# A change to a kernel

A Trainium2 kernel in raw Bass. Each change is traced through the code before it is run; then its result is given, and at the end why.

## The inputs

From the reference program:

~~~python
kernel_name = 'mk_macaron_d1_jaxref_r8_72c62c'
~~~

The reference program's inputs, by name, type and shape:

~~~text
L0_attn_x: float32 [4, 512, 256]
L0_attn_wq_codes: float32 [256, 2048]
L0_attn_wq_scales: float32 [8, 2048]
L0_attn_bq: float32 [2048]
L0_attn_wk_codes: float32 [256, 2048]
L0_attn_wk_scales: float32 [8, 2048]
L0_attn_bk: float32 [2048]
L0_attn_wv_codes: float32 [256, 2048]
L0_attn_wv_scales: float32 [8, 2048]
L0_attn_bv: float32 [2048]
L0_attn_wo_codes: float32 [2048, 256]
L0_attn_wo_scales: float32 [64, 256]
L0_attn_bo: float32 [256]
L0_ffn_router_w: float32 [16, 256]
L0_ffn_gate_w: float32 [16, 256, 128]
L0_ffn_up_w: float32 [16, 256, 128]
L0_ffn_down_w: float32 [16, 128, 256]
L0_ffn_shared_gate_w: float32 [256, 256]
L0_ffn_shared_up_w: float32 [256, 256]
L0_ffn_shared_down_w: float32 [256, 256]
~~~

## The kernel

This version passes the check below. Parts that the changes do not touch are left out, as marked.

~~~python
from contextlib import ExitStack
import concourse.bass as bass
from concourse import mybir
P = 128
F32 = mybir.dt.float32
F32R = mybir.dt.float32r
BF16 = mybir.dt.bfloat16
I32 = mybir.dt.int32
U32 = mybir.dt.uint32
ALU = mybir.AluOpType
ACT = mybir.ActivationFunctionType
AX_X = mybir.AxisListType.X
SP_ENGINE = mybir.EngineType.SP
PE_ENGINE = mybir.EngineType.PE
B, S, D = 4, 512, 256
NTOK = B * S
NT = NTOK // P
KT = D // P
H, HD = 16, 128
QB = S // P
NE, TOPK, FE, FS = 16, 2, 128, 256
HG = 4
# ... lines 23 to 26 left out
REGION = NTOK + P
SPARE = NE * REGION
XROWS = SPARE + P
ROW = D + 1
NR = 48
NPAIR = NR // 2
W_SH = KT * 2 * FS + (FS // P) * D
W_EX = KT * 2 * FE + D
CH = W_EX
# ... lines 36 to 46 stand in the diff
C_POW = C_I + NR
C_N = C_POW + 6
# ... lines 49 to 54 left out
O_PM = Y_WORDS
O_RAW = O_PM + QB * S
WORK = O_RAW + STAGES * CH
def wait(eng, sem, value):
    if value > 0:
        eng.wait_ge(sem, value)
class Carver:
    def __init__(self, tensor, start=0):
        self.t, self.at = tensor, start
    def cut(self, words):
        a = self.t[:, self.at:self.at + words]
        self.at += words
        return a
class Steps:
    def __init__(self, eng, sem):
        self.eng, self.sem, self.n = eng, sem, 0
    def did(self, ins):
        ins.then_inc(self.sem, 1)
        self.n += 1
    def settle(self):
        self.eng.wait_ge(self.sem, self.n)
    def link(self, ins):
        self.did(ins)
        self.settle()
class Views:
    pass
SEMAPHORES = (
    "cst_in rw_in rw tri pads b_in bo_in bo bias w_hi w_lo e_in dv av pool_steps "
# ... lines 83 to 90 stand in the diff
    "wprep q k v s t o y q_hi q_lo k_hi k_lo v_hi v_lo max exp rsum norm norm_act t_hi t_lo o_hi o_lo y_add"
).split()
def build(nc, t):
    with ExitStack() as ctx:
        def sb(name, shape, dt=F32):
            return ctx.enter_context(nc.sbuf_tensor(name, shape, dt))
        m = Views()
        m.X = sb("X", [P, NT, D])
        R = sb("R", [P, R_WORDS], F32R)
        work = sb("work", [P, WORK])
# ... lines 101 to 104 left out
        m.target = sb("target", [P, TOPK, NT], I32)
# ... lines 106 to 110 left out
        m.rstd = sb("rstd", [P, 2, NT])
        m.rw = sb("rw", [P, KT, 2, NE], F32R)
# ... lines 113 to 119 left out
        m.pos = sb("pos", [P, TOPK, NT], I32)
        m.tab = sb("tab", [1, 6, NE])
        m.frow = sb("frow", [1, NE], I32)
        m.toff = sb("toff", [1, NR], I32)
        m.words = sb("words", [1, NR // 6], I32)
        m.bias = sb("bias", [P, 3, H])
# ... lines 126 to 128 left out
        m.bank = [ctx.enter_context(nc.psum_tensor(f"bank{i}", [P, 512], F32)) for i in range(8)]
        m.xs_dram = [nc.dram_tensor(f"xs_dram{f}", (XROWS, ROW), F32, kind="Internal").ap() for f in range(2)]
        m.y_dram = nc.dram_tensor("y_dram", (TOPK * NTOK, D), F32, kind="Internal").ap()
        m.w_dram = nc.dram_tensor("w_dram", (NE, P, 2 * W_EX), F32, kind="Internal").ap()
        m.xT = R[:, O_XT:O_SH].rearrange("p (l k n) -> p l k n", l=2, k=KT)
# ... lines 134 to 136 left out
        m.hT = c.cut(2 * 2 * S).rearrange("p (j l n) -> p j l n", j=2, l=2)
# ... lines 138 to 145 left out
        m.kT = c.cut(2 * S).rearrange("p (l n) -> p l n", l=2)
        m.PT = c.cut(2 * QB * S).rearrange("p (l b n) -> p l b n", l=2, b=QB)
        m.oT = c.cut(2 * S).rearrange("p (l n) -> p l n", l=2)
        assert c.at <= R_WORDS
        Yw = work[:, 0:Y_WORDS]
        m.rows = Yw.rearrange("p (t d) -> p t d", t=NT)
        m.yb = Yw[:, 0:TOPK * QB * D].rearrange("p (b k t d) -> p b k t d", b=1, k=TOPK, t=QB)
        m.y1 = m.PT.rearrange("p l b n -> p (l b n)")[:, 0:TOPK * QB * D].bitcast(F32)\
            .rearrange("p (k t d) -> p k t d", k=TOPK, t=QB)
        m.yx = R[:, O_Z:O_Z + B * TOPK * QB * D].bitcast(F32).rearrange("p (b k t d) -> p b k t d", b=B, k=TOPK, t=QB)
        m.xna = Yw[:, TOPK * QB * D:2 * TOPK * QB * D].rearrange("p (b t d) -> p b t d", b=2, t=QB)
# ... lines 157 to 159 left out
        Pw = work[:, O_PM:O_RAW]
        m.Pm = Pw.rearrange("p (q n) -> p q n", q=QB)
        m.tri_one = Pw[:, 0:2 * P]
        c = Carver(Pw, 2 * P)
        m.ind = c.cut(NR // 2 * NE)[0:1].rearrange("p (t e) -> p t e", e=NE)
# ... lines 165 to 178 stand in the diff
            s[name] = ctx.enter_context(nc.semaphore(name if len(name) > 2 else f"a_{name}"))
            return s[name]
        for name in SEMAPHORES:
            sem(name)
# ... lines 183 to 189 stand in the diff
        @block.sync
        def _(sp):
            sync_program(nc, sp, t, m, s)
        @block.gpsimd
        def _(pool):
            pool_program(nc, pool, m, s)
        @block.scalar
        def _(act):
            act_program(nc, act, m, s)
        @block.vector
        def _(dve):
            dve_program(nc, dve, m, s)
        @block.tensor
# ... lines 203 to 209 stand in the diff
    return [m.We[:, c - SH_CHUNKS, l, :] for l in range(2)]
def shared_banks(f, step):
    return (6, 0) if f == 0 and step < EARLY[0] else (0, 6)
def batch_of(u):
    return (u // HG) % B
def group_of(u):
    return u // (HG * B)
START = {1: ("V", 4), 2: ("V", 5), 3: ("V", 6), 4: ("V", 7), 6: ("V", 8), 7: ("V", 9), 8: ("V", 11),
# ... lines 218 to 228 left out
def sync_program(nc, sp, t, m, s):
# ... lines 230 to 232 left out
    def chunk(c):
        wait(sp, s["w_lo"], c - STAGES + 1)
        sp.dma_start(m.stg[:, c % STAGES, :], t["ffn_w"][:, c * CH:(c + 1) * CH]).then_inc(m.staged[c % STAGES], 16)
# ... lines 236 to 238 left out
    sp.dma_start(m.rwT[:], t["router"].rearrange("p (k e) -> p k e", k=KT)).then_inc(s["rw_in"], 16)
    x_load(2)
    sp.dma_start(m.tri_one, t["tri_one"]).then_inc(s["cst_in"], 16)
    sp.dma_start(m.target[:], t["target"].rearrange("p (k t) -> p k t", k=TOPK)).then_inc(s["cst_in"], 16)
    chunk(0)
    x_load(3)
# ... lines 245 to 265 stand in the diff
        for i0 in range(0, NR, 8):
# ... lines 267 to 289 stand in the diff
        sp.dma_start(m.raw[:, 0, b, :], t["codes"][n]).then_inc(m.raw_in[b], 16)
        for k in range(4):
            sp.dma_start(m.raw[32 * k:32 * k + 32, 1, b, :], t["scales"][n:n + 1, k, :].broadcast_to([32, PART]))\
                .then_inc(m.raw_in[b], 16)
    def presplit(e):
        wait(sp, s["pre_mul"], 2 * (e - 1))
        sp.dma_start(m.pre_raw[:, e % 2, :], t["ffn_w"][:, W_SH + e * W_EX:W_SH + (e + 1) * W_EX])\
            .then_inc(s["pre_in"], 16)
# ... lines 298 to 311 stand in the diff
    y_loads(0, 0)
# ... lines 313 to 322 left out
    sp.wait_ge(s["xta"], KT * B)
    sp.dma_start(m.bo, t["bo"].broadcast_to([P, D])).then_inc(s["bo_in"], 16)
    first = 0
    for g, to in ((1, FIRST_PRE), (2, SECOND_PRE), (3, NE)):
        for e in range(first, to):
            presplit(e)
            presplit_out(e)
# ... lines 330 to 335 stand in the diff
    sp.wait_ge(s["v"], 48)
# ... lines 337 to 349 left out
    for e in (5, 6, 7, 12, 13, 14, 15):
# ... lines 351 to 360 stand in the diff
    for b in range(B):
        out_v = t["out"][b * S:(b + 1) * S, :].rearrange("(p t) d -> p t d", p=P)
        for h in range(2):
            sp.wait_ge(s["comb1"], 2 * b + h + 1)
            n = QB * b + 2 * h
# ... lines 366 to 412 stand in the diff
    st = Steps(pool, s["pool_steps"])
    pool.wait_ge(s["b_in"], 16)
    st.link(nc.gpsimd.tensor_scalar(m.bias[:, 0, :], m.bias[:, 0, :], SM_SCALE, None, ALU.mult))
    nc.gpsimd.memset(m.tab[:, 5, 0:1], 0.0).then_inc(s["bias"], 1)
    pool.wait_ge(s["r_dn"], NPAIR)
    values = [("v", i) for i in range(HG)]
    others = [(a, i) for i in range(HG) for a in "qko"]
    def weights(g, kinds):
        for kind, hh in kinds:
# ... lines 422 to 427 left out
            if kind == "v":
                wait(pool, s["v"], 16 * g - 16)
                hi, lo = (m.Wv[:, g % 2, l, :, hh * HD:(hh + 1) * HD] for l in range(2))
                src = codes.rearrange("p (k n) -> p k n", k=KT)
            else:
                hi, lo = (m.Wh[:, hh, "qko".index(kind), l, :] for l in range(2))
# ... lines 434 to 438 left out
    def presplit(e):
# ... lines 440 to 442 left out
        hi, lo = (m.pre_w[:, l, :].bitcast(F32R) for l in range(2))
# ... lines 444 to 464 left out
    def normalize(q):
        pool.wait_ge(s["rstd1"], q + 1)
        for i in range(QB * q, QB * q + QB):
            nc.gpsimd.tensor_scalar(m.rows[:, i, 0:D], m.X[:, i, :], m.mv[:, i, 0:1], m.rstd[:, 0, i:i + 1],
                                    ALU.subtract, ALU.mult).then_inc(s["xn_pool1"], 1)
        pool.wait_ge(s["xn_pool1"], QB * (q + 1))
    rank = m.rk_sb.rearrange("p (t e) -> p t e", e=NE).unsqueeze(1).broadcast_to([P, TOPK, QB, NE])
    def positions(q):
        g, hot = nc.gpsimd, m.hot[:, q % 2]
        pool.wait_ge(s["rk_sb"], q + 1)
        st.link(g.tensor_tensor(hot, hot, rank, ALU.mult))
        for n in (8, 4, 2, 1):
            st.link(g.tensor_tensor(hot[:, :, :, 0:n], hot[:, :, :, 0:n], hot[:, :, :, n:2 * n], ALU.add))
        g.tensor_copy(m.pos[:, :, QB * q:QB * q + QB], hot[:, :, :, 0]).then_inc(s["posp"], 1)
# ... lines 479 to 486 stand in the diff
    scatter(1, 3)
    results(1)
def act_program(nc, act, m, s):
    X, bank = m.X, m.bank
    lnact = [0]
    def rstd(ph, q):
# ... lines 493 to 497 left out
        nc.scalar.activation(ln[:, 2, :], ln[:, 1, :], ACT.Exp, scale=-0.5).then_inc(s["lnact"], 1)
        lnact[0] += 1
    def normalize(ph, q, dst, tiles):
        act.wait_ge(s[f"rstd{ph}"], q + 1)
        for i in tiles:
# ... lines 503 to 508 stand in the diff
    rows_of = lambda q: m.rows[:, QB * q:QB * q + QB, :]
    split = iter(range(NCHUNK))
    def split_hi(count):
        for _, c in zip(range(count), split):
            act.wait_ge(m.staged[c % STAGES], 16 * (c // STAGES + 1))
            nc.scalar.activation(chunk_place(m, c)[0], m.stg[:, c % STAGES, :], ACT.Copy).then_inc(s["w_hi"], 1)
    def shared(f, k):
        act.wait_ge(s["gu"], 2 * QB * f + k + 1)
        wait(act, s["h_lo"], 2 * QB * f + k - 1)
        nc.scalar.activation(m.sg[:, k % 2, :], bank[4 + k % 2][:], ACT.Silu).then_inc(s["silu"], 1)
    def shared_hi(f, k):
        act.wait_ge(s["h"], 2 * QB * f + k + 1)
        wait(act, s["dn"], 2 * QB * f + 2 * (k // 2))
        nc.scalar.activation(m.hT[:, k % 2, 0, :], m.sg[:, k % 2, :], ACT.Copy).then_inc(s["h_hi"], 1)
    def tiles(f):
        for p in range(-1, NPAIR + 2):
            if p + 1 < NPAIR:
                b = (p + 1) % 2
                act.wait_ge(s["r_xt"], NPAIR * f + p + 2)
                wait(act, s["r_gu"], NPAIR * f + p)
                nc.scalar.activation(m.xsT[:, b, 0].rearrange("p j n -> p (j n)"), bank[b][:], ACT.Copy)\
                    .then_inc(s["r_xhi"], 1)
# ... lines 531 to 541 stand in the diff
                wait(act, s["r_dn"], NPAIR * f + p - 2)
# ... lines 543 to 553 stand in the diff
    def xt_his(ph, q, bk):
        for kt in range(KT):
# ... lines 556 to 560 left out
    nc.scalar.activation(m.rw[:, :, 0, :], m.rwT[:], ACT.Copy).then_inc(s["rw"], 1)
    xt_his(0, 0, 0)
    rstd(0, 1)
# ... lines 564 to 575 stand in the diff
        shared(0, k)
        shared_hi(0, k)
# ... lines 578 to 580 left out
    for k in range(2 * EARLY[0], 2 * QB - 1):
# ... lines 582 to 591 stand in the diff
        act.wait_ge(s["v"], n + 1)
        wait(act, s["o"], 4 * (n // 4) - 4)
        nc.scalar.activation(m.V[:, n // 4 % 2, 0, n % 4, :], bank[bk][:], ACT.Copy).then_inc(s["v_hi"], 1)
    def qk_hi(bk, dst, name, u, which):
        h = HG * group_of(u) + u % HG
        act.wait_ge(s[name], u + 1)
        wait(act, s["s"], 4 * u)
        nc.scalar.activation(dst[:, 0, :], bank[bk][:], ACT.Identity, bias=m.bias[:, which, h:h + 1],
                             scale=1.0).then_inc(s[f"{name}_hi"], 1)
    def exp_(u, qb):
        act.wait_ge(s["max"], 4 * u + (qb + 1))
        wait(act, s["t"], 4 * u)
# ... lines 604 to 609 left out
    def t_hi(u, kb):
        act.wait_ge(s["t"], 4 * u + (kb + 1))
        wait(act, s["o"], u)
        nc.scalar.activation(m.PT[:, 0, kb, :], bank[4 + kb % 2][:], ACT.Copy).then_inc(s["t_hi"], 1)
# ... lines 614 to 617 left out
        elif kind in ("Ta", "T1"):
# ... lines 619 to 653 left out
    for u in range(UNITS):
# ... lines 655 to 682 left out
        wait(act, s["y"], u)
        h = HG * group_of(u) + u % HG
        nc.scalar.activation(m.oT[:, 0, :], bank[1][:], ACT.Identity, bias=m.bias[:, 2, h:h + 1],
                             scale=1.0).then_inc(s["o_hi"], 1)
        if u in STATS_END:
            rstd(*STATS_END[u])
# ... lines 689 to 694 stand in the diff
    choice_weights(1)
    shared_hi(1, 1)
# ... lines 697 to 703 left out
def dve_program(nc, dve, m, s):
    X, bank = m.X, m.bank
    v_ = nc.vector
    st = Steps(dve, s["dv"])
# ... lines 708 to 718 left out
    def rstd(ph, q):
        ve, r0, a, b = (m.ln[:, q % 2, i, :] for i in (0, 2, 3, 4))
        tiles = slice(QB * q, QB * q + QB)
# ... lines 722 to 724 left out
        st.link(v_.scalar_tensor_tensor(out=a, in0=ve, scalar=-0.5, in1=r0, op0=ALU.mult, op1=ALU.mult))
        st.link(v_.tensor_tensor(b, a, r0, ALU.mult))
        st.link(v_.scalar_tensor_tensor(out=m.rstd[:, 0, tiles], in0=b, scalar=1.5, in1=r0, op0=ALU.add, op1=ALU.mult))
        v_.scalar_tensor_tensor(out=m.rstd[:, 1, tiles], in0=m.mv[:, tiles, 0], scalar=-1.0,
                                in1=m.rstd[:, 0, tiles], op0=ALU.mult, op1=ALU.mult).then_inc(s[f"rstd{ph}"], 1)
    def normalize(ph, q, dst, tiles):
        for i in tiles:
            n = QB * q + i
            v_.tensor_scalar(dst[:, i, 0:D], X[:, n, :], m.mv[:, n, 0:1], m.rstd[:, 0, n:n + 1],
                             ALU.subtract, ALU.mult).then_inc(s[f"xn_dve{ph}"], 1)
    def xt_lo(ph, q, kt, bk):
# ... lines 736 to 740 left out
    def split_lo(count):
        for _, c in zip(range(count), split):
            hi, lo = chunk_place(m, c)
            dve.wait_ge(s["w_hi"], c + 1)
            v_.tensor_tensor(lo, m.stg[:, c % STAGES, :], hi.bitcast(F32), ALU.subtract).then_inc(s["w_lo"], 1)
    iota = m.iota.unsqueeze(1).unsqueeze(1).broadcast_to([P, TOPK, QB, NE])
    def choose(f, q, L):
# ... lines 748 to 752 left out
        if f == 1 and q >= 2:
            dve.wait_ge(s["posp"], q - 1)
# ... lines 755 to 767 left out
    def positions(f, q, rank):
        hot = m.hot[:, q % 2]
        dve.wait_ge(s[f"rank{f}"], q + 1)
        st.link(v_.tensor_tensor(hot, hot, rank.unsqueeze(1).broadcast_to([P, TOPK, QB, NE]), ALU.mult))
        with nc.allow_low_precision(reason="whole numbers below 2 ** 24"):
# ... lines 773 to 782 stand in the diff
                                 c1[:, C_J:C_J + NE].unsqueeze(1).broadcast_to([1, NE, NE]), ALU.is_gt))
        st.link(v_.reduce_sum(tiles_e, sq, AX_X))
        st.link(v_.tensor_tensor(sq, tiles_e.unsqueeze(1).broadcast_to([1, NE, NE]),
                                 c1[:, C_LT:C_LT + NE * NE].rearrange("p (a b) -> p a b", a=NE), ALU.mult))
        st.link(v_.reduce_sum(base, sq, AX_X))
        st.link(v_.tensor_tensor(cum, tiles_e, base, ALU.add))
        st.link(v_.tensor_scalar(gap, tiles_e, float(-P), float(REGION), ALU.mult, ALU.add))
    def tables(f):
        te, off = m.te[:, 0, :], m.te[:, 1, :]
        n = NR // 2
        for i in range(2):
            part = slice(i * n, (i + 1) * n)
            tiles_i = c1[:, C_I + i * n:C_I + (i + 1) * n].unsqueeze(2).broadcast_to([1, n, NE])
            st.link(v_.tensor_tensor(m.ind[:], cum.unsqueeze(1).broadcast_to([1, n, NE]), tiles_i, ALU.is_le))
            st.link(v_.reduce_sum(te[:, part], m.ind[:], AX_X))
            st.link(v_.tensor_tensor(m.ind[:], m.ind[:], gap.unsqueeze(1).broadcast_to([1, n, NE]), ALU.mult))
            st.link(v_.reduce_sum(off[:, part], m.ind[:], AX_X))
        st.link(v_.scalar_tensor_tensor(out=off, in0=c1[:, C_I:C_I + NR], scalar=float(P), in1=off,
                                        op0=ALU.mult, op1=ALU.add))
        v_.tensor_scalar(m.toff[:], off, float(SPARE), None, ALU.min).then_inc(s[f"toff{f}"], 1)
        st.link(v_.tensor_scalar(te, te, float(NE - 1), None, ALU.min))
        six = te.rearrange("p (j c) -> p j c", c=6)
        pw = c1[:, C_POW:C_POW + 6].unsqueeze(1).broadcast_to([1, NR // 6, 6])
        st.link(v_.tensor_tensor(six, six, pw, ALU.mult))
        with nc.allow_low_precision(reason="whole numbers below 2 ** 24"):
            v_.reduce_sum(m.words[:], six, AX_X).then_inc(s[f"words{f}"], 1)
    def choice_weights(f):
# ... lines 810 to 812 left out
        st.link(v_.reciprocal(m.wt[:, 0, :], a))
        st.link(v_.tensor_tensor(m.wt[:, 1, :], m.wt[:, 0, :], e2, ALU.mult))
    def shared_h(f, k):
        j = k % 2
        dve.wait_ge(s["silu"], 2 * QB * f + k + 1)
        v_.tensor_tensor(m.sg[:, j, :], bank[shared_banks(f, k // 2)[0] + j][:], m.sg[:, j, :], ALU.mult).then_inc(s["h"], 1)
        dve.wait_ge(s["h_hi"], 2 * QB * f + k + 1)
        v_.tensor_tensor(m.hT[:, j, 1, :], m.sg[:, j, :], m.hT[:, j, 0, :].bitcast(F32), ALU.subtract)\
            .then_inc(s["h_lo"], 1)
    def shared_add(f, step):
        for i in range(2):
            dve.wait_ge(s["dn"], 2 * QB * f + 2 * step + i + 1)
            x2 = X[:, QB * step + 2 * i:QB * step + 2 * i + 2, :].rearrange("p t d -> p (t d)")
            v_.scalar_tensor_tensor(out=x2, in0=bank[shared_banks(f, step)[1] + i][:], scalar=0.5, in1=x2, op0=ALU.mult, op1=ALU.add)\
                .then_inc(s["x_add"], 1)
    def tiles(f):
        for p in range(-1, NPAIR + 1):
            if p + 1 < NPAIR:
                b = (p + 1) % 2
                dve.wait_ge(s["r_xhi"], NPAIR * f + p + 2)
                v_.tensor_tensor(m.xsT[:, b, 1].rearrange("p j n -> p (j n)"), bank[b][:],
                                 m.xsT[:, b, 0].rearrange("p j n -> p (j n)").bitcast(F32), ALU.subtract)\
                    .then_inc(s["r_xlo"], 1)
# ... lines 836 to 846 stand in the diff
                v_.tensor_tensor(m.hrT[:, b, 1, :], bank[4 + b][:, 0:2 * P], m.hrT[:, b, 0, :].bitcast(F32),
                                 ALU.subtract).then_inc(s["r_hlo"], 1)
    y_of = lambda b: m.y1 if b == 1 else m.yb[:, 0]
    def combine_half(b, k):
# ... lines 851 to 854 left out
        for i in range(QB):
            n = QB * b + i
            ins = v_.scalar_tensor_tensor(out=X[:, n, :], in0=y_of(b)[:, k, i, :], scalar=m.wt[:, k, n:n + 1],
# ... lines 858 to 866 left out
        for kt in range(KT):
# ... lines 868 to 870 left out
    K0 = te3(bank[3][:, 0:QB * NE])
    CNT = bank[2][0:1, 2 * QB * NE:2 * QB * NE + NE]
# ... lines 873 to 881 left out
    v_.tensor_tensor(m.rw[:, :, 1, :], m.rwT[:], m.rw[:, :, 0, :].bitcast(F32), ALU.subtract).then_inc(s["rw"], 1)
# ... lines 883 to 906 left out
    positions(0, 2, K0)
    xt_lo("0", 3, 1, 1)
# ... lines 909 to 944 stand in the diff
    def v_lo(n, bk=0):
# ... lines 946 to 952 left out
        v_.scalar_tensor_tensor(out=dst[:, 1, :], in0=bank[bk][:], scalar=m.bias[:, which, h:h + 1],
                                in1=dst[:, 0, :].bitcast(F32), op0=ALU.add, op1=ALU.subtract)\
            .then_inc(s[f"{name}_lo"], 1)
    def max_(u, qb):
        dve.wait_ge(s["s"], 4 * u + (qb + 1))
        wait(dve, s["exp"], 4 * u + qb - 3)
        v_.reduce_max(m.mx[:, qb:qb + 1], bank[2 + qb % 2][:], AX_X, negate=True).then_inc(s["max"], 1)
    def rsum(u, qb):
        dve.wait_ge(s["exp"], 4 * u + (qb + 1))
        wait(dve, s["norm_act"], 2 * u)
        v_.reciprocal(m.ri[:, qb:qb + 1], m.sm[:, qb:qb + 1]).then_inc(s["rsum"], 1)
    def norm(u, qb):
        dve.wait_ge(s["rsum"], 4 * u + (qb + 1))
        v_.tensor_scalar(m.Pm[:, qb, :], m.Pm[:, qb, :], m.ri[:, qb:qb + 1], None, ALU.mult).then_inc(s["norm"], 1)
# ... lines 967 to 970 left out
    def y_add(it):
# ... lines 972 to 975 left out
        for i in range(2):
            x2 = X[:, QB * b + 2 * i:QB * b + 2 * i + 2, :].rearrange("p t d -> p (t d)")
            ins = v_.tensor_tensor(x2, bank[6 + i][:], x2, ALU.add)
# ... lines 979 to 985 left out
        elif kind in ("Ta", "T1"):
# ... lines 987 to 1033 left out
    for u in range(UNITS):
# ... lines 1035 to 1063 left out
        if u in STATS_END:
            ph, q = STATS_END[u]
# ... lines 1066 to 1076 stand in the diff
    xt_los("1", 3, 2)
# ... lines 1078 to 1084 stand in the diff
    choice_weights(1)
    shared_add(1, 0)
    for step in range(1, EARLY[1]):
# ... lines 1088 to 1091 left out
    def combine(b):
        dve.wait_ge(m.y_in[b], 64)
        dve.wait_ge(s["x_add"], 2 * QB + 2 * (b + 1))
        for k in range(TOPK):
            for i in range(QB):
                n = QB * b + i
                ins = v_.scalar_tensor_tensor(out=X[:, n, :], in0=m.yx[:, b, k, i, :], scalar=m.wt[:, k, n:n + 1],
# ... lines 1099 to 1111 left out
    for step in range(EARLY[1], QB - 1):
# ... lines 1113 to 1119 left out
def product(nc, out, pairs, first=True):
# ... lines 1121 to 1126 left out
def pe_program(nc, pe, m, s):
    bank, xT, ident = m.bank, m.xT, m.ident
    def transposed(ph, q, kt, bk, src):
        for i in range(QB):
            last = nc.tensor.transpose(bank[bk][:, i * P:(i + 1) * P], src[:, i, kt * P:(kt + 1) * P], ident)
        last.then_inc(s[f"xt{ph}"], 1)
# ... lines 1133 to 1150 stand in the diff
        flat = m.A[:].rearrange("p t e -> p (t e)")
        at = (1 + QB * q) * NE
# ... lines 1153 to 1159 left out
    def counts(f, out):
        for i in range(NT):
            last = nc.tensor.matmul(out, m.one[:], m.A[:, i + 1, :], start=(i == 0), stop=(i == NT - 1))
        last.then_inc(s[f"cnt{f}"], 1)
    Wg = [m.Wsh[:, l, 0:W_SH - 2 * D].rearrange("p (k g n) -> p k g n", k=KT, g=2) for l in range(2)]
    Wd = [m.Wsh[:, l, W_SH - 2 * D:W_SH].rearrange("p (j n) -> p j n", j=2) for l in range(2)]
    def gate_up(f, k):
        step, j = k // 2, k % 2
        wait(pe, s["h"], 2 * QB * f + k - 1)
        tok = slice(step * S, (step + 1) * S)
# ... lines 1170 to 1173 left out
    def down(f, step):
        pe.wait_ge(s["h_lo"], 2 * QB * f + step * 2 + 2)
        for i in range(2):
            wait(pe, s["x_add"], 2 * QB * f + 2 * (step - 1) + i + 1)
            for qb in (2 * i, 2 * i + 1):
                tok = slice(qb * P, (qb + 1) * P)
                last = product(nc, bank[shared_banks(f, step)[1] + i][:, (qb % 2) * D:(qb % 2 + 1) * D],
# ... lines 1181 to 1190 stand in the diff
            if p + 1 < NPAIR:
                b = (p + 1) % 2
                wait(pe, s["r_xlo"], NPAIR * f + p)
                for j in range(2):
                    i = 2 * (p + 1) + j
                    pe.wait_ge(m.xs_in[i % NT], XS_F * f + 16 * (i // NT + 1))
                    for kt in range(KT):
                        at = (j * KT + kt) * P
                        last = nc.tensor.transpose(bank[b][:, at:at + P], m.rows[:, i % NT, kt * P:(kt + 1) * P], ident)
                last.then_inc(s["r_xt"], 1)
            if 0 <= p < NPAIR:
                b = p % 2
                es = [expert(2 * p + j) for j in range(2)]
                if f == 0:
                    pe.wait_ge(s["w_lo"], min(SH_CHUNKS + 2 * p + 2, NCHUNK))
                pe.wait_ge(s["r_xlo"], NPAIR * f + p + 1)
                wait(pe, s["r_h"], NPAIR * f + p - 1)
# ... lines 1208 to 1234 left out
    L0, K0 = bank[2][:, 0:2 * QB * NE], bank[3][:, 0:QB * NE]
    CNT = bank[2][:, 2 * QB * NE:2 * QB * NE + NE]
    def first(q):
        pe.wait_ge(s["xn_act0"], QB * (q + 1) - 2)
        pe.wait_ge(s["xn_dve0"], 2)
        for kt in range(KT):
# ... lines 1241 to 1245 left out
    def first_ranks(q):
        wait(pe, s["pos0"], q)
        ranks(0, q, K0)
    first(0)
    pe.wait_ge(s["rw"], 2)
# ... lines 1251 to 1262 left out
    pe.wait_ge(s["l_read0"], QB)
    counts(0, CNT)
    pe.wait_ge(s["w_lo"], SH_CHUNKS)
    gate_up(0, 0)
    gate_up(0, 1)
# ... lines 1268 to 1278 stand in the diff
        pe.wait_ge(s["r_ev"], NPAIR * (f + 1))
        for step in range(EARLY[f], QB):
# ... lines 1281 to 1288 left out
    for kt in range(KT):
        transposed("a", 0, kt, 2 + kt, xna(0))
    def proj(u, which, bk, name):
        b, hh = batch_of(u), u % HG
        w_ = m.Wh[:, hh, which].rearrange("p l (k n) -> p l k n", k=KT)
        tok = slice(b * S, (b + 1) * S)
        product(nc, bank[bk][:], [(w_[:, 0, kt, :], w_[:, 1, kt, :], xT[:, 0, kt, tok], xT[:, 1, kt, tok])
                                  for kt in range(KT)]).then_inc(s[name], 1)
    def v_block(n, bk=0):
        it, jb = n // 4, n % 4
        pe.wait_ge(s["wprep"], (it // B) * PARTS_G + HG)
        pe.wait_ge(s["xt_loa"], KT * (it % B) + KT)
        tok = slice((it % B) * S + jb * P, (it % B) * S + (jb + 1) * P)
# ... lines 1302 to 1360 left out
        elif kind in ("Ta", "T1"):
# ... lines 1362 to 1438 left out
    pe.wait_ge(s["l_read1"], 3)
# ... lines 1440 to 1443 left out
    pe.wait_ge(s["xn_act1"], 2)
    pe.wait_ge(s["xn_dve1"], 2)
    transposed("1", 3, 0, 2, rows_of(3))
    pe.wait_ge(s["pos1"], 1)
    transposed("1", 3, 1, 3, rows_of(3))
    logits(1, 3, L0)
    ranks(1, 3, K0)
# ... lines 1451 to 1464 stand in the diff
    c[:, C_ID:C_ID + P] = np.eye(P)
# ... lines 1466 to 1473 left out
def kernel(**inputs):
# ... lines 1475 to 1481 left out
    def rows(x):
# ... lines 1483 to 1519 left out
~~~

## The check

Each version is built for the chip and then run in the instruction-level simulator with its race detector on. The run must end, and the outputs must be finite and agree with the reference within bounds. A version can fail by a data race, a semaphore race, a deadlock, NaN or inf, wrong values, a read of memory that it has not written, or a refusal by the build. The simulator fills memory that was never written with NaN and refuses most reads of bytes that still belong to an earlier tile.

## Change 1, to the kernel above

~~~diff
--- before.py
+++ after.py
@@ -36,11 +36,13 @@
 SH_CHUNKS = W_SH // CH
 NCHUNK = SH_CHUNKS + NE
 STAGES = 3
-PRE_CHUNKS = 11
+PRE_CHUNKS = 9
+WITH_PAIR = (2, 2, 1, 1, 1, 1, 1)
+CHUNK_AT = {2: 9, 3: 10, 4: 11, 6: 12, 8: 13, 10: 14, 12: 15, 14: 16, 15: 17}
+RESULTS = 3
 EARLY = (2, 2)
 FIRST_PRE = 3
 SECOND_PRE = 9
-FILLS_FIRST = (NE, 12)
 PART = 2 * HD
 PARTS_G = 4 * HG
 C_ID, C_IOTA, C_J, C_EB, C_LT, C_I = 0, 128, 144, 160, 176, 432
@@ -83,8 +85,8 @@
     "pre_in pre_mul pre_out "
     "rstd0 rstda rstd1 ve0 vea ve1 lnact xn_act0 xn_acta xn_act1 xn_dve0 xn_dvea xn_dve1 xn_pool1 "
     "xt0 xta xt1 xt_hi0 xt_hia xt_hi1 xt_lo0 xt_loa xt_lo1 "
-    "lg0 lg1 lg_sb rk_sb l_read0 l_read1 hot0 hot1 e2_0 e2_1 rank0 rank1 cnt0 cnt1 pos0 pos1 posp meta0 meta1 frow0 frow1 "
-    "fill0 fill1 fill_on scat_a scat_b scat_2 toff0 toff1 words0 words1 "
+    "lg0 lg1 lg_sb rk_sb l_read0 l_read1 hot0 hot1 e2_0 e2_1 rank0 rank1 cnt0 cnt1 pos0 pos1 posp meta frow0 xn2 "
+    "fill0 empty scat_a scat_b scat_2 toff0 toff1 words0 words1 "
     "gu silu h h_hi h_lo dn x_add "
     "r_xt r_xhi r_xlo r_gu r_silu r_h r_ht "
     "r_hhi r_hlo r_dn r_ev comb0 comb1 out "
@@ -165,14 +167,16 @@
         m.te = c.cut(2 * NR)[0:1].rearrange("p (a t) -> p a t", a=2)
         m.rwT = c.cut(KT * NE).rearrange("p (k e) -> p k e", k=KT)
         m.sg = Pw[:, 4 * D:4 * D + 2 * S].rearrange("p (j n) -> p j n", j=2)
-        m.dnb = Pw[:, 0:2 * 2 * D].rearrange("p (b n) -> p b n", b=2)
-        m.sgr = Pw[:, 4 * D:4 * D + 4 * P].rearrange("p (b j n) -> p b j n", b=2, j=2)
-        m.hr = Pw[:, 4 * D + 4 * P:4 * D + 8 * P].rearrange("p (b j n) -> p b j n", b=2, j=2)
+        c = Carver(Pw)
+        m.dnb = c.cut(RESULTS * 2 * D).rearrange("p (b n) -> p b n", b=RESULTS)
+        m.hr = c.cut(4 * P).rearrange("p (b j n) -> p b j n", b=2, j=2)
         Rw = work[:, O_RAW:WORK]
         m.stg = Rw.rearrange("p (b n) -> p b n", b=STAGES)
-        c = Carver(Rw, 2 * 4 * PART)
+        c = Carver(Rw, STAGES * CH - 3 * QB * NE)
         m.lg_sb = c.cut(2 * QB * NE)
         m.rk_sb = c.cut(QB * NE)
+        m.rows_2 = Rw[:, 0:2 * QB * ROW].rearrange("p (t d) -> p t d", t=2 * QB)
+        assert 2 * QB * ROW <= STAGES * CH - 3 * QB * NE
         m.raw = Rw[:, 0:2 * 4 * PART].rearrange("p (c b n) -> p c b n", c=2, b=4)
         s = {}
         def sem(name):
@@ -183,7 +187,7 @@
         m.x_in = [sem(f"x_in{i}") for i in range(QB)]
         m.staged = [sem(f"staged{i}") for i in range(STAGES)]
         m.xs_in = [sem(f"xs_in{i}") for i in range(NT)]
-        m.res = [sem(f"res{i}") for i in range(4)]
+        m.res = [sem(f"res{i}") for i in range(2 * RESULTS)]
         m.y_in = [sem(f"y_in{i}") for i in range(B)]
         m.raw_in = [sem(f"raw_in{i}") for i in range(4)]
         block = ctx.enter_context(nc.Block())
@@ -203,7 +207,7 @@
         def _(pe):
             pe_program(nc, pe, m, s)
 XS_F = 16 * (NR // NT)
-RES_F = 16 * (NR // 4)
+RES_F = 16 * (NR // (2 * RESULTS))
 def chunk_place(m, c):
     if c < SH_CHUNKS:
         return [m.Wsh[:, l, c * CH:(c + 1) * CH] for l in range(2)]
@@ -245,21 +249,22 @@
     chunk(1)
     chunk(2)
     sp.dma_start(m.bias[:], t["attn_bias"].rearrange("p (a h) -> p a h", a=3)).then_inc(s["b_in"], 16)
-    for f in range(2):
-        sp.dma_start(m.xs_dram[f][SPARE:XROWS, :], t["empty"]).then_inc(s["pads"], 16)
-    def fills(f):
-        sp.wait_ge(s[f"frow{f}"], 1)
+    sp.dma_start(m.xs_dram[0][SPARE:XROWS, :], t["empty"]).then_inc(s["pads"], 16)
+    def fills():
+        sp.wait_ge(s["frow0"], 1)
         for e0 in range(0, NE, 8):
             _, at = nc.values_load_multi_w_load_instructions(
                 m.frow[0:1, e0:e0 + 8], engines=[SP_ENGINE], min_val=0, max_val=XROWS - P)
-            for e, v in enumerate(at, e0):
-                yield
-                sp.dma_start(m.xs_dram[f][bass.ds(v, P), :], t["empty"])\
-                    .then_inc(s[f"fill{f}" if e < FILLS_FIRST[f] else "fill_on"], 16)
-    def tile_loads(f, more_fills):
+            for v in at:
+                sp.dma_start(m.xs_dram[0][bass.ds(v, P), :], t["empty"]).then_inc(s["fill0"], 16)
+    def empty_region(e):
+        rows = m.xs_dram[1][e * REGION:min((e + 1) * REGION, XROWS), :].rearrange("(a p) d -> a p d", p=P)
+        sp.dma_start(rows, t["empty"].unsqueeze(0).broadcast_to([rows.shape[0], P, ROW])).then_inc(s["empty"], 16)
+    def tile_loads(f):
         sp.wait_ge(s[f"toff{f}"], 1)
-        sp.wait_ge(s["pads"], 32)
-        sp.wait_ge(s[f"fill{f}"], 16 * FILLS_FIRST[f])
+        if f == 0:
+            sp.wait_ge(s["pads"], 16)
+            sp.wait_ge(s["fill0"], 16 * NE)
         for half in ("scat_a", "scat_b"):
             sp.wait_ge(s[half], 16 * 2 * QB * (f + 1))
         sp.wait_ge(s["scat_2"], 16 * NT * (f + 1))
@@ -267,23 +272,20 @@
             _, at = nc.values_load_multi_w_load_instructions(
                 m.toff[0:1, i0:i0 + 8], engines=[SP_ENGINE], min_val=0, max_val=XROWS - P)
             for i, v in enumerate(at, i0):
-                if f == 0 and i >= 2 and i % 2 == 0 and PRE_CHUNKS + i // 2 - 1 < NCHUNK:
-                    chunk(PRE_CHUNKS + i // 2 - 1)
-                if i == FILLS_FIRST[f] < NE:
-                    sp.wait_ge(s["fill_on"], 16 * (NE - i))
+                if f == 0 and i in CHUNK_AT:
+                    chunk(CHUNK_AT[i])
                 if i >= NT:
                     sp.wait_ge(s["r_xt"], NPAIR * f + i // 2 - NT // 2 + 1)
-                    sp.wait_ge(m.res[i % 4], RES_F * f + 16 * ((i - NT) // 4 + 1))
+                    sp.wait_ge(m.res[i % (2 * RESULTS)], RES_F * f + 16 * ((i - NT) // (2 * RESULTS) + 1))
                 sp.dma_start(m.rows[:, i % NT, :], m.xs_dram[f][bass.ds(v, P), :]).then_inc(m.xs_in[i % NT], 16)
-                next(more_fills, None)
     def y_loads(f, b):
         for k in range(TOPK):
             r0 = k * NTOK + b * S
             place = m.yx[:, b, k] if f else m.y1[:, k] if b == 1 else m.yb[:, 0, k]
             sp.dma_start(place, m.y_dram[r0:r0 + S, :].rearrange("(p t) d -> p t d", p=P)).then_inc(m.y_in[b], 16)
     def results_landed(f):
-        for i in range(4):
-            sp.wait_ge(m.res[i], RES_F * (f + 1))
+        for sem in m.res:
+            sp.wait_ge(sem, RES_F * (f + 1))
     def part(n):
         b = n % 4
         wait(sp, s["wprep"], n - 3)
@@ -298,14 +300,10 @@
     def presplit_out(e):
         sp.wait_ge(s["pre_mul"], 2 * (e + 1))
         sp.dma_start(m.w_dram[e], m.pre_w.rearrange("p l n -> p (l n)")).then_inc(s["pre_out"], 16)
-    for c in range(STAGES, 9):
+    for c in range(STAGES, PRE_CHUNKS):
         chunk(c)
-    f0 = fills(0)
-    for _ in range(FILLS_FIRST[0] + 1):
-        next(f0, None)
-    for c in range(9, PRE_CHUNKS):
-        chunk(c)
-    tile_loads(0, f0)
+    fills()
+    tile_loads(0)
     for n in range(4):
         part(n)
     results_landed(0)
@@ -330,6 +328,9 @@
         first = to
         for n in range(g * PARTS_G + (HG if g == 1 else 0), (g + 1) * PARTS_G):
             part(n)
+            e = (n - PARTS_G - HG) // 2
+            if n % 2 and e <= NE:
+                empty_region(e)
     def expert(e):
         sp.dma_start(m.We[:, e].bitcast(F32).rearrange("p l n -> p (l n)"), m.w_dram[e]).then_inc(s["e_in"], 16)
     sp.wait_ge(s["pre_out"], 16 * NE)
@@ -351,10 +352,7 @@
         expert(e)
     sp.wait_ge(s["y"], UNITS)
     expert(11)
-    f1 = fills(1)
-    for _ in range(FILLS_FIRST[1] + 1):
-        next(f1, None)
-    tile_loads(1, f1)
+    tile_loads(1)
     results_landed(1)
     for b in range(B):
         y_loads(1, b)
@@ -366,47 +364,55 @@
             sp.dma_start(out_v[:, 2 * h:2 * h + 2, :], m.X[:, n:n + 2, :]).then_inc(s["out"], 16)
     sp.wait_ge(s["out"], 2 * 16 * B)
 def pool_program(nc, pool, m, s):
-    metas = [0, 0]
-    def place_of_results(f, k, tiles):
-        nc.gpsimd.tensor_copy(m.rows[:, tiles, D:ROW].bitcast(I32), m.target[:, k, tiles].unsqueeze(2))\
-            .then_inc(s[f"meta{f}"], 1)
-        metas[f] += 1
-        pool.wait_ge(s[f"meta{f}"], metas[f])
+    metas = [0]
+    def marked(rows, k, tiles):
+        nc.gpsimd.tensor_copy(rows[:, :, D:ROW].bitcast(I32), m.target[:, k, tiles].unsqueeze(2)).then_inc(s["meta"], 1)
+        metas[0] += 1
+        pool.wait_ge(s["meta"], metas[0])
     def scatter(f, q):
-        n = QB * f + q + 1
+        tiles = slice(QB * q, QB * q + QB)
+        rows = m.rows[:, tiles, :]
+        copied = f == 1 and q >= 2
+        second = m.rows_2[:, QB * (q - 2):QB * (q - 1), :] if copied else rows
         if f == 0:
             pool.wait_ge(s["xn_act0"], QB * (q + 1) - 2)
             pool.wait_ge(s["xn_dve0"], 2)
-        elif q == QB - 1:
-            pool.wait_ge(s["xn_act1"], 2)
-            pool.wait_ge(s["xn_dve1"], 2)
-        place_of_results(f, 0, slice(QB * q, QB * q + QB))
-        if f == 0:
             pool.wait_ge(s["pos0"], q + 1)
-        elif q >= 2:
-            pool.wait_ge(s["pos1"], q - 1)
         else:
-            pool.wait_ge(s["posp"], q + 1)
+            marked(rows, 0, tiles)
+            if copied:
+                marked(second, 1, tiles)
+                pool.wait_ge(s["pos1"], q - 1)
+            else:
+                pool.wait_ge(s["posp"], q + 1)
+            if q == QB - 1:
+                pool.wait_ge(s["xn_act1"], 2)
+                pool.wait_ge(s["xn_dve1"], 2)
         for k in range(TOPK):
+            if k == 1 and f == 1 and q == QB - 1:
+                pool.wait_ge(s["xn2"], QB)
             for half in range(2):
-                tiles = range(QB * q + 2 * half, QB * q + 2 * half + 2)
-                if k == 1:
-                    pool.wait_ge(s[("scat_a", "scat_b")[half]], 32 * n)
-                    place_of_results(f, 1, slice(tiles[0], tiles[0] + 2))
-                for i in tiles:
+                first = ("scat_a", "scat_b")[half]
+                if k == 1 and not copied:
+                    pool.wait_ge(s[first], 32 * (QB * f + q + 1))
+                    n = QB * q + 2 * half
+                    marked(m.rows[:, n:n + 2, :], 1, slice(n, n + 2))
+                for i in (2 * half, 2 * half + 1):
+                    n = QB * q + i
                     nc.gpsimd.indirect_dma_start(
-                        out=m.xs_dram[f], out_offset=bass.IndirectOffsetOnAxis(ap=m.pos[:, k, i:i + 1], axis=0),
-                        in_=m.rows[:, i, :], in_offset=None)\
-                        .then_inc(s["scat_2" if k else ("scat_a", "scat_b")[half]], 16)
+                        out=m.xs_dram[f], out_offset=bass.IndirectOffsetOnAxis(ap=m.pos[:, k, n:n + 1], axis=0),
+                        in_=(second if k else rows)[:, i, :], in_offset=None)\
+                        .then_inc(s["scat_2" if k else first], 16)
     last_row = pool.to_reg(TOPK * NTOK - 1)
     def results(f):
         for i in range(NR):
             pool.wait_ge(s["r_ev"], NPAIR * f + i // 2 + 1)
             nc.gpsimd.indirect_dma_start(
                 out=m.y_dram, out_offset=bass.IndirectOffsetOnAxis(ap=m.rows[:, i % NT, D:ROW].bitcast(I32), axis=0),
-                in_=m.dnb[:, i // 2 % 2, (i % 2) * D:(i % 2 + 1) * D], in_offset=None, bounds_check=last_row,
-                oob_is_err=False).then_inc(m.res[i % 4], 16)
+                in_=m.dnb[:, i // 2 % RESULTS, (i % 2) * D:(i % 2 + 1) * D], in_offset=None, bounds_check=last_row,
+                oob_is_err=False).then_inc(m.res[i % (2 * RESULTS)], 16)
     pool.wait_ge(s["cst_in"], 48)
+    marked(m.rows, 0, slice(0, NT))
     for q in range(QB):
         scatter(0, q)
     results(0)
@@ -479,8 +485,10 @@
     normalize(0)
     normalize(1)
     positions(0)
+    pool.wait_ge(s["empty"], 16 * (NE + 1))
     scatter(1, 0)
     normalize(2)
+    st.link(nc.gpsimd.tensor_copy(m.rows_2[:, 0:QB, 0:D], m.rows[:, 2 * QB:3 * QB, 0:D]))
     positions(1)
     scatter(1, 1)
     scatter(1, 2)
@@ -503,6 +511,11 @@
             nc.scalar.activation(dst[:, i, 0:D], X[:, QB * q + i, :], ACT.Identity,
                                  bias=m.rstd[:, 1, QB * q + i:QB * q + i + 1],
                                  scale=m.rstd[:, 0, QB * q + i:QB * q + i + 1]).then_inc(s[f"xn_act{ph}"], 1)
+    def second_rows(q, dst):
+        for i in range(QB):
+            n = QB * q + i
+            nc.scalar.activation(dst[:, i, 0:D], X[:, n, :], ACT.Identity, bias=m.rstd[:, 1, n:n + 1],
+                                 scale=m.rstd[:, 0, n:n + 1]).then_inc(s["xn2"], 1)
     def xt_hi(ph, q, kt, bk):
         act.wait_ge(s[f"xt{ph}"], KT * q + kt + 1)
         nc.scalar.activation(m.xT[:, 0, kt, q * S:(q + 1) * S], bank[bk][:], ACT.Copy).then_inc(s[f"xt_hi{ph}"], 1)
@@ -531,11 +544,11 @@
             if 0 <= p < NPAIR:
                 b = p % 2
                 act.wait_ge(s["r_gu"], NPAIR * f + p + 1)
-                wait(act, s["r_h"], NPAIR * f + p - 1)
+                wait(act, s["r_ht"], NPAIR * f + p - 1)
                 gate = bank[2 + b][:].rearrange("p (j n) -> p j n", j=2)[:, :, 0:FE]
-                nc.scalar.activation(m.sgr[:, b], gate, ACT.Silu).then_inc(s["r_silu"], 1)
-                if f == 0:
-                    split_hi(1)
+                nc.scalar.activation(m.hr[:, b], gate, ACT.Silu).then_inc(s["r_silu"], 1)
+                if f == 0 and p < len(WITH_PAIR):
+                    split_hi(WITH_PAIR[p])
             if 0 <= p - 1 < NPAIR:
                 b = (p - 1) % 2
                 act.wait_ge(s["r_ht"], NPAIR * f + p)
@@ -543,11 +556,11 @@
                 nc.scalar.activation(m.hrT[:, b, 0, :], bank[4 + b][:, 0:2 * P], ACT.Copy)\
                     .then_inc(s["r_hhi"], 1)
             if 0 <= p - 2:
-                b = p % 2
+                b = (p - 2) % RESULTS
                 act.wait_ge(s["r_dn"], NPAIR * f + p - 1)
                 for j in range(2):
-                    wait(act, m.res[2 * b + j], RES_F * f + 16 * ((p - 2) // 2))
-                nc.scalar.activation(m.dnb[:, b, :], bank[6 + b][:], ACT.Copy).then_inc(s["r_ev"], 1)
+                    wait(act, m.res[2 * b + j], RES_F * f + 16 * ((p - 2) // RESULTS))
+                nc.scalar.activation(m.dnb[:, b], bank[6 + p % 2][:], ACT.Copy).then_inc(s["r_ev"], 1)
     def choice_weights(f):
         act.wait_ge(s[f"hot{f}"], QB)
         nc.scalar.activation(m.dl[:, 1, :], m.dl[:, 0, :], ACT.Exp).then_inc(s[f"e2_{f}"], 1)
@@ -564,12 +577,12 @@
     normalize(0, 1, rows_of(1), range(QB))
     xt_his(0, 1, 0)
     rstd(0, 2)
+    normalize(0, 2, rows_of(2), range(QB))
     split_hi(1)
-    normalize(0, 2, rows_of(2), range(QB))
     xt_his(0, 2, 0)
     rstd(0, 3)
+    normalize(0, 3, rows_of(3), range(QB))
     split_hi(2)
-    normalize(0, 3, rows_of(3), range(QB))
     xt_his(0, 3, 0)
     split_hi(3)
     for k in range(2 * EARLY[0]):
@@ -582,10 +595,10 @@
         shared(0, k)
         shared_hi(0, k)
     shared(0, 2 * QB - 1)
+    shared_hi(0, 2 * QB - 1)
     nc.scalar.preload_act_table_set("natural_log_exp_and_others")
     choice_weights(0)
     rstd("a", 0)
-    shared_hi(0, 2 * QB - 1)
     normalize("a", 0, xna(0), (2, 3))
     xt_his("a", 0, 2)
     def v_hi(n, bk=0):
@@ -689,6 +702,7 @@
     rstd("1", 3)
     normalize("1", 3, rows_of(3), (2, 3))
     xt_his("1", 3, 2)
+    second_rows(3, m.rows_2[:, QB:2 * QB, :])
     shared(1, 0)
     shared_hi(1, 0)
     shared(1, 1)
@@ -773,10 +787,11 @@
             v_.reduce_sum(m.pos[:, :, QB * q:QB * q + QB], hot, AX_X).then_inc(s[f"pos{f}"], 1)
     c1 = m.cst[0:1]
     count, tiles_e, base, cum, gap = (m.tab[:, i, :] for i in range(5))
-    def free_rows(f, cnt):
+    def counted(f, cnt):
         dve.wait_ge(s[f"cnt{f}"], 1)
         st.link(v_.tensor_copy(count, cnt))
-        v_.tensor_tensor(m.frow[:], count, c1[:, C_EB:C_EB + NE], ALU.add).then_inc(s[f"frow{f}"], 1)
+    def free_rows():
+        v_.tensor_tensor(m.frow[:], count, c1[:, C_EB:C_EB + NE], ALU.add).then_inc(s["frow0"], 1)
     def tables_expert():
         sq = m.ind[:, 0:NE, :]
         st.link(v_.tensor_tensor(sq, count.unsqueeze(2).broadcast_to([1, NE, NE]),
@@ -836,11 +851,10 @@
             if 0 <= p < NPAIR:
                 b = p % 2
                 dve.wait_ge(s["r_silu"], NPAIR * f + p + 1)
-                wait(dve, s["r_ht"], NPAIR * f + p - 1)
                 up = bank[2 + b][:].rearrange("p (j n) -> p j n", j=2)[:, :, FE:2 * FE]
-                v_.tensor_tensor(m.hr[:, b], up, m.sgr[:, b], ALU.mult).then_inc(s["r_h"], 1)
-                if f == 0:
-                    split_lo(1)
+                v_.tensor_tensor(m.hr[:, b], up, m.hr[:, b], ALU.mult).then_inc(s["r_h"], 1)
+                if f == 0 and p < len(WITH_PAIR):
+                    split_lo(WITH_PAIR[p])
             if 0 <= p - 1:
                 b = (p - 1) % 2
                 dve.wait_ge(s["r_hhi"], NPAIR * f + p)
@@ -909,36 +923,35 @@
     split_lo(2)
     choose(0, 3, L0)
     positions(0, 3, K0)
-    free_rows(0, CNT)
     split_lo(1)
+    counted(0, CNT)
+    free_rows()
+    tables_expert()
+    tables(0)
     shared_h(0, 0)
-    tables_expert()
     shared_h(0, 1)
-    shared_h(0, 2)
-    tables(0)
-    shared_h(0, 3)
-    shared_add(0, 0)
-    for step in range(2, EARLY[0]):
+    for step in range(1, EARLY[0]):
         shared_h(0, 2 * step)
+        shared_add(0, step - 1)
         shared_h(0, 2 * step + 1)
-        shared_add(0, step - 1)
     split_lo(PRE_CHUNKS - 6)
     shared_add(0, EARLY[0] - 1)
     tiles(0)
     xna = lambda b: m.xna[:, b % 2]
-    for k in range(2 * EARLY[0], 2 * QB - 1):
-        shared_h(0, k)
+    for step in range(EARLY[0], QB):
+        shared_h(0, 2 * step)
+        if step > EARLY[0]:
+            shared_add(0, step - 1)
+        shared_h(0, 2 * step + 1)
     choice_weights(0)
     combine_half(0, 0)
     combine_half(0, 1)
     combined(0)
     statistics("a", 0)
-    shared_h(0, 2 * QB - 1)
+    shared_add(0, QB - 1)
     rstd("a", 0)
     dve.wait_ge(s["rstda"], 1)
     normalize("a", 0, xna(0), (0, 1))
-    for step in range(EARLY[0], QB):
-        shared_add(0, step)
     combine_half(1, 0)
     xt_los("a", 0, 2)
     combine_half(1, 1)
@@ -1066,11 +1079,11 @@
             dve.wait_ge(s["y_add"], 13 + q)
             st.settle()
             statistics(ph, q)
+    positions(1, 2, K0)
     y_add(UNITS // 4 - 1)
     dve.wait_ge(s["y_add"], UNITS // 4)
     st.settle()
     statistics("1", 3)
-    positions(1, 2, K0)
     rstd("1", 3)
     dve.wait_ge(s["rstd1"], QB)
     normalize("1", 3, m.rows[:, 3 * QB:4 * QB, :], (0, 1))
@@ -1078,7 +1091,7 @@
     shared_h(1, 0)
     choose(1, 3, L0)
     positions(1, 3, K0)
-    free_rows(1, CNT)
+    counted(1, CNT)
     shared_h(1, 1)
     tables_expert()
     tables(1)
@@ -1133,18 +1146,18 @@
     rows_of = lambda q: m.rows[:, QB * q:QB * q + QB, :]
     xna = lambda b: m.xna[:, b % 2]
     def logits(f, q, out):
-        pe.wait_ge(s[f"xt_lo{f}"], KT * q + KT)
         n = 2 * NE
-        for i in range(QB):
-            tok = slice(q * S + i * P, q * S + (i + 1) * P)
-            for kt in range(KT):
-                both, hi = m.rw[:, kt].rearrange("p l e -> p (l e)"), m.rw[:, kt, 0, :]
+        for kt in range(KT):
+            pe.wait_ge(s[f"xt_lo{f}"], KT * q + kt + 1)
+            both, hi = m.rw[:, kt].rearrange("p l e -> p (l e)"), m.rw[:, kt, 0, :]
+            for i in range(QB):
+                tok = slice(q * S + i * P, q * S + (i + 1) * P)
                 if kt == 0:
-                    nc.tensor.matmul(out[:, i * n:(i + 1) * n], xT[:, 0, kt, tok], both, start=True, stop=False)
+                    nc.tensor.matmul(out[:, i * n:(i + 1) * n], xT[:, 0, kt, tok], both, start=i == 0, stop=False)
                 nc.tensor.matmul(out[:, i * n:i * n + NE], xT[:, 1, kt, tok], hi, start=False, stop=False)
                 if kt > 0:
                     last = nc.tensor.matmul(out[:, i * n:(i + 1) * n], xT[:, 0, kt, tok], both, start=False,
-                                            stop=kt == KT - 1)
+                                            stop=i == QB - 1)
         last.then_inc(s[f"lg{f}"], 1)
     def ranks(f, q, out):
         pe.wait_ge(s[f"hot{f}"], q + 1)
@@ -1181,10 +1194,12 @@
                                [(m.hT[:, j, 0, tok], m.hT[:, j, 1, tok], Wd[0][:, j, :], Wd[1][:, j, :])
                                 for j in range(2)])
             last.then_inc(s["dn"], 1)
-    def tiles(f):
+    def tile_words(f):
         pe.wait_ge(s[f"words{f}"], 1)
         _, word = nc.values_load_multi_w_load_instructions(
             m.words[0:1, :], engines=[PE_ENGINE], min_val=0, max_val=(1 << 24) - 1)
+        return word
+    def tiles(f, word):
         def expert(tile):
             return pe.snap((word[tile // 6] >> (4 * (tile % 6))) & (NE - 1), min_val=0, max_val=NE - 1)
         for p in range(-1, NPAIR + 2):
@@ -1268,11 +1283,13 @@
     for step in range(EARLY[0]):
         if step + 1 < EARLY[0]:
             gate_up(0, 2 * step + 2)
+        else:
+            word = tile_words(0)
         down(0, step)
         if step + 1 < EARLY[0]:
             gate_up(0, 2 * step + 3)
     pe.wait_ge(s["x_add"], 2 * EARLY[0])
-    tiles(0)
+    tiles(0, word)
     def shared_late(f):
         gate_up(f, 2 * EARLY[f])
         gate_up(f, 2 * EARLY[f] + 1)
@@ -1451,14 +1468,18 @@
     pe.wait_ge(s["l_read1"], QB)
     counts(1, CNT)
     pe.wait_ge(s["y_add"], UNITS // 4)
+    if EARLY[1] == 1:
+        word = tile_words(1)
     down(1, 0)
     for step in range(1, EARLY[1]):
         gate_up(1, 2 * step)
         gate_up(1, 2 * step + 1)
+        if step + 1 == EARLY[1]:
+            word = tile_words(1)
         down(1, step)
     pe.wait_ge(s["x_add"], 2 * QB + 2 * EARLY[1])
     pe.wait_ge(s["e_in"], 16 * NE)
-    tiles(1)
+    tiles(1, word)
     shared_late(1)
 def _constants(np):
     c = np.zeros((P, C_N), np.float32)
~~~

### Trace

1. Hunks in order.
 - Constants: `PRE_CHUNKS` 11 to 9; new `WITH_PAIR`, `CHUNK_AT`, `RESULTS = 3`; `FILLS_FIRST` goes.
 - Semaphores: `meta`, `xn2`, `empty` added; `frow1`, `fill1`, `fill_on`, `meta0`, `meta1` dropped.
 - Views: `dnb` grows to three slots, `sgr` goes, `hr` is used in place; `lg_sb` and `rk_sb` move; `rows_2` is new; six `res` semaphores.
 - sync: `xs_dram[1]` is filled by `empty_region`; chunk loads follow `CHUNK_AT`; the `res` waits use modulus 6.
 - pool: `marked`, a new `scatter`, `dnb` indexed modulo 3, a copy into `rows_2`.
 - act: `second_rows`, in-place `hr`, `WITH_PAIR` splits, three-slot eviction, `shared_hi(0, 7)` moved up.
 - dve: `counted` and `free_rows`, in-place `hr`, reordered shared steps, `positions(1, 2, K0)` earlier.
 - PE: `logits` has kt outermost with one start per bank; `tile_words` is split off `tiles`.

2. Chunks. `W_SH` = 1024 + 512 = 1536 and `CH` = 512 + 256 = 768, so `SH_CHUNKS` = 2 and `NCHUNK` = 18. `WITH_PAIR` sums to 9, and 9 + 9 = 18. Could the SP and the splits wait on each other? `chunk(c)` waits `w_lo` ≥ c − 2.
 - Chunks 9, 10 and 11 (i = 2, 3, 4) need 7, 8, 9, which the splits before the tiles give.
 - Pair 0 on ACT needs tiles 2 and 3, issued after chunks 9 and 10, and splits those two: `w_lo` = 11.
 - Chunk 12 (i = 6) needs 10. Pair 1 needs tiles 4 and 5, then splits 11 and 12.
 - Chunk 17 (i = 15) needs 15, reached at pair 3, which needs tiles up to 9.
 No cycle.

3. Empty regions. `e = (n - PARTS_G - HG) // 2` for odd n: n = 21 gives 0, n = 53 gives 16, so 17 DMAs. `REGION` is 2176 = 17 · 128; region 16 has 128 rows. The pool waits `s["empty"], 16 * (NE + 1)` = 272 before `scatter(1, 0)`. All of `xs_dram[1]` is written and the full count is awaited. Closed.

4. `rows_2` and its neighbours. `rows_2` holds 8 · 257 = 2056 words, `lg_sb` starts at 2304 − 192 = 2112, and `raw` ends at 2048. The two small buffers miss `raw` and `rows_2`. The pool's copy into `rows_2` is linked through `st.link`; the ACT half signals `xn2`, awaited as `pool.wait_ge(s["xn2"], QB)` before its scatter. The column D bytes come from `marked(second, 1, tiles)`. Each byte has a writer before the scatter. The readers of `raw` lie in left-out lines of `weights`.

5. `logits`. With `start=i == 0`, the first matmul clears the bank's bits; later columns find them clear and overwrite, then accumulate. The Trainium skill's PSUM page gives this idiom for disjoint columns of one bank. Closed.

6. In-place `hr`. ACT writes `m.hr[:, b]`, DVE multiplies it into itself, PE transposes it. ACT now has `wait(act, s["r_ht"], NPAIR * f + p - 1)`, so at p = 2 pair 0's transpose is done. Closed.

7. Row slots against modulus 6. Tile i goes into slot i % 16, whose column D is the offset list of result i − 16. The new wait is `m.res[i % (2 * RESULTS)]` ≥ 16 · ((i − 16) // 6 + 1). Does it name result i − 16?
 - i = 16: `res[4]` ≥ 16, which is result 4. Slot 0 needs result 0, on `res[0]`.
 - i = 18: `res[0]` ≥ 16, which is result 0. Slot 2 needs result 2, on `res[2]`.
 - i = 22: `res[4]` ≥ 32, which is result 10; slot 6 needs result 6.
 - i = 46: `res[4]` ≥ 96, which is result 34; slot 14 needs result 30.
 With four semaphores the residues agreed (16 % 4 = 0); 16 % 6 = 4 breaks that. Result 0 was issued before result 4 on the pool queue, but the DMA page says one queue does not order completions; only the semaphore's full count does. `r_xt` covers only the transposes. ACT waits for `res[0]` only when evicting pair 3, after pair 2's results could land. So the load of tile 16 into slot 0 has no printed order after the offset read of result 0. In practice the earlier DMA is likely finished. A possible race.

8. Is there a hang there? Tile i waits at most for result i − 12, which is pair i/2 − 6, evicted at p = i/2 − 4, needing tiles of pair i/2 − 3, already issued. No hang.

9. `dnb` against `sg`. Both lie in `Pw`, 2048 words. `m.sg = Pw[:, 4 * D:4 * D + 2 * S]` is words 1024 to 2048, so `sg[:, 0]` is 1024 to 1536. New `dnb` is 3 · 512 = 1536 words, so slot 2 is exactly 1024 to 1536. The old `dnb` ended at 1024. Early use: `sg` of the early steps is done before the tiles, since PE passes `down`, which waits `h_lo`, before `tiles(0, word)`. That direction closes.

10. The other direction, after the tiles. The last pair is 23, and 23 % 3 = 2, so `(p - 2) % RESULTS` puts the last eviction in slot 2. It increments `r_ev` to 24. The pool then issues results 46 and 47 with `in_=m.dnb[:, i // 2 % RESULTS, ...]`, which is `dnb[:, 2]`, signalling `res[4]` and `res[5]`. ACT's next shared step is k = 4: `shared(0, 4)` writes `m.sg[:, 0, :]`, the same words. Its waits are `s["gu"]` ≥ 5 and `s["h_lo"]` ≥ 3. Does `gu` imply the results have landed? PE's `shared_late` issues `gate_up(0, 4)` even before it waits `r_ev` ≥ 24; the printed part of `gate_up` waits only `h`. `h_lo` 3 came from the early steps. Only the SP's `results_landed(0)` waits for the last `res` counts, and it feeds no printed wait of ACT's here.

11. Left-out lines: 578 to 580 on ACT must hold the remaining early splits and `tiles(0)`, and `xna` must be defined before its use below. They are unchanged from a layout in which `sg` and `dnb` did not meet, so nothing there had cause to wait for the last results. Four lines of `gate_up` are also unseen.

12. Timing. ACT's Silu follows its own last eviction almost at once, as `gu` 5 does not depend on that eviction. The pool still has to see `r_ev`, generate descriptors and read 512 words per partition; the DMA page puts a DMA's fixed cost near 2 µs. The write lands over bytes not yet read. The same layout recurs in f = 1, since `EARLY[1]` leaves k = 4 for after the tiles.

13. DVE order. `shared_h(0, 2)`, then `shared_add(0, 0)`, which needs `dn` 2; PE gives it after `gate_up(0, 2)` and `h_lo` 2. `tile_words(0)` waits `words0`, now made before `shared_h(0, 0)`. No cycle.

14. Ranking. The overlap of `sg[:, 0]` with `dnb[:, 2]` is unordered on every schedule and bites at the end of the first tile phase. The residue fault of step 7 comes earlier in time but is likely only formal. Both are accesses to one SBUF range that nothing orders, so the forecast is a data race.

Verdict before the run: it fails with a data race (chance of passing: 5 in 100).

### Result

The version failed with a data race.

~~~text
RaceCondition: Single-core race (core 0)
WRITE(work) without proper synchronization with prior op READ(work) that updates res4 to 128, but this WRITE only waited on res4 >= 112. The prior op is SDMA packets on SWDGE queue 0 (qPoolDynamic) engines 0,1,2,3,4,5,6,7,8,9,10,11,12,13,14,15 (#78 on engine 0).
Prior Instruction I-2589 :  PL DMACopy wait:S[r_ev]>=24 out=[dt.float32@y_dram_set:[[256, 4096], [1, 256]]] in=[dt.float32@work_set+5136:[[8464, 128], [1, 256]], dt.int32@work_set+3854:[[8464, 128], [1, 1]], R[Pool_val_4095_2359]] queue=qPoolDynamic mode=Copy oob_is_err=False cce_op=AluOpType.bypass single_packet=False ant_dge_precooked=False  update:S[res4]+=16
Current Instruction I-3825 : ACT Activation wait:S[h_lo]>=3 out=[dt.float32@work_set+5136:[[8464, 128], [1, 512]]] in=[dt.float32@bank4_set:[[512, 128], [1, 512]], 0, 1, 0] func=ActivationFunctionType.Silu  update:S[silu]++1
~~~

## Trying a fix

Steps 9 and 10 found this. I-2589 is result 46, reading `dnb[:, 2]`; I-3825 is `shared(0, 4)`, writing `sg[:, 0]`. ACT's last eviction gives `res4` 112 = 16 · (23 // 3); `RES_F` is 128. A repair makes ACT await slot 2's last results, `res[4]` and `res[5]`, in both phases.

~~~diff
--- before.py
+++ after.py
@@ -529,4 +529,7 @@
         act.wait_ge(s["gu"], 2 * QB * f + k + 1)
         wait(act, s["h_lo"], 2 * QB * f + k - 1)
+        if k == 2 * EARLY[f]:
+            for done in m.res[2 * (RESULTS - 1):]:
+                act.wait_ge(done, RES_F * (f + 1))
         nc.scalar.activation(m.sg[:, k % 2, :], bank[4 + k % 2][:], ACT.Silu).then_inc(s["silu"], 1)
     def shared_hi(f, k):
~~~

Counts of 128, then 256, cover every read of slot 2 before `sg[:, 0]` is rewritten. `sg[:, 1]` lies over `hr`, whose last read ACT awaits through `r_ht`. No cycle appears: the pool issues results 46 and 47 after ACT's own `r_ev`. Step 7 seems harmless, since a later result's full count follows earlier reads on each ring, and the SP's waits accumulate. The second phase, with `rows_2` and left-out lines, has not run yet and is the main risk. Chance of passing: 80 in 100.

The patched version passed the check.

The run confirms the cause and the placed waits in the simulator; the patched version was not run on a chip. The patch cures the fault: the results on `res[4]` and `res[5]` read the two halves of slot 2, all inside `sg[:, 0]`, and the two waits cover both. Since result 47 follows result 46 on each ring, its full count on `res[5]` alone would cover both reads. It gives up the overlap of ACT's first late shared step with the last results. The end of ACT's `tiles(f)` would serve as well. The other hunks are not proven one by one.

## Why change 1 failed

The rule comes from the Trainium skill's DMA page: of the counts of a DMA's own semaphore, only the full one shows that it is finished, so a compute instruction on another engine that writes over bytes that a DMA reads needs a wait which covers that DMA. Before the change `dnb` ended where `sg` began, at word 1024 of `Pw`, so no such wait was needed. Results on a chip could be wrong: the DMA could send Silu values to `y_dram`.

The trace in hindsight. The forecast was right, and steps 9 and 10 decided it.

Step 7 is false in "no printed order after the offset read of result 0". Within one ring a later packet's write comes after an earlier packet's read. The message shows result 46 on the pool's queue, spread over all 16 engines, and the other results come from the same call with the same shape, so the full count of result 4 covers the read of result 0. The residue arithmetic recounts correctly. Where a wait names an earlier result than the slot needs (i = 18), the SP has already waited for a later one (result 5, at i = 17). The patched version keeps these waits unchanged and passes. Step 14 repeats the error with "residue fault", whose accesses it also calls unordered; of the overlap of `sg[:, 0]` with `dnb[:, 2]` that is true.

Steps 2, 10 and 11 leaned partly on left-out lines. The failing run stopped before f = 1, so it did not show the recurrence of step 12; the patched version places its waits in both phases.

To carry over. When a buffer that DMAs read gains slots inside a shared region, recompute its end against every other view of that region, and find for each later writer the wait that covers the last DMA out of the new slot.
